# A change to a kernel

A Trainium2 kernel in Tile for eight cores. Each change is traced through the code before it is run; then its result is given, and at the end why.

## The inputs

From the reference program:

~~~python
kernel_name = 'mk_adj_resnorm_d1_adj_r2_c4870f'
_drawn_inputs = setup_float32
def setup_float32(seed: int=0):
    np.random.seed(seed)
    _w = jnp.asarray
    def _rec_inputs():
        import jax
        import jax.numpy as jnp
        _gk = jax.random.key(0)
        x = -0.001547 + 1.001 * jax.random.normal(jax.random.fold_in(_gk, 1), (1354, 64), jnp.float32)
        _w = (1.0 + jnp.arange(1354, dtype=jnp.float32)) ** (-0.5)
        _w = _w / _w.mean()
        _pij = jnp.clip(0.0118168 * _w[:, None] * _w[None, :], 0.0, 1.0)
        _a = jax.random.uniform(jax.random.fold_in(_gk, 2), (1354, 1354)) < _pij
        _a = jnp.logical_or(_a, jnp.eye(1354, dtype=bool))
        _af = _a.astype(jnp.float32)
        _af = _af * jax.random.uniform(jax.random.fold_in(_gk, 3), (1354, 1354), jnp.float32, 0.05, 1)
        adj = _af
        return (x, adj)
    x, adj = _rec_inputs()
    def _L0_gnn_setup():
        import jax, jax.numpy as jnp
        import numpy as np
        def _laplacian(A):
            d = jnp.sum(A, axis=-1)
            dinv = 1.0 / jnp.sqrt(d)
            return A * dinv[:, None] * dinv[None, :]
        def _poly(A, theta):
            t = jax.nn.sigmoid(theta)
            N = A.shape[-1]
            P = jnp.eye(N, dtype=A.dtype)
            seg = P
            for i in range(theta.shape[0]):
                seg = seg @ A
                P = P + seg * t[i]
            return P
        key = jax.random.key(0)
        k1, k2, k3, k4 = jax.random.split(key, 4)
        N, DIN, DOUT, K_CHEB = (2048, 64, 64, 2)
        return {'x': jax.random.normal(k1, (N, DIN), dtype=jnp.float32), 'A': jax.random.uniform(k2, (N, N), dtype=jnp.float32), 'theta': jax.random.normal(k3, (K_CHEB,), dtype=jnp.float32), 'W': jax.random.normal(k4, (DOUT, DIN), dtype=jnp.float32) / np.float32(np.sqrt(DIN)), 'b': jnp.zeros((DOUT,), dtype=jnp.float32), 'k': 4}
    _L0_gnn_all = _L0_gnn_setup()
    _L0_gnn_in = {k: v for k, v in _L0_gnn_all.items() if k in ('theta', 'W', 'b')}
    del _L0_gnn_all
    return {'x': x, 'adj': adj, 'L0_gnn_theta': _L0_gnn_in['theta'], 'L0_gnn_W': _L0_gnn_in['W'], 'L0_gnn_b': _L0_gnn_in['b']}
def setup_float32(seed=0):
    import zlib
    import numpy as np
    out = dict(_drawn_inputs(seed))
    spreads = {'L0_gnn_b': (0.0, 0.1)}
    factors = {'L0_gnn_theta': 64.0}
    for name, (base, spread) in spreads.items():
        noise = np.random.default_rng([zlib.crc32(name.encode()), seed]).standard_normal(out[name].shape)
        drawn = base * np.exp(spread * noise) if base else spread * noise
        out[name] = jnp.asarray(drawn.astype(out[name].dtype))
    for name, factor in factors.items():
        out[name] = (out[name] * factor).astype(out[name].dtype)
    return out
def setup_inputs():
    return {k: jnp.asarray(v).astype(jnp.bfloat16) for k, v in setup_float32(0).items()}
~~~

## The kernel

This version passes the check below.

~~~python
import numpy as np
import concourse.bass as bass
from concourse import mybir
BF = mybir.dt.bfloat16
F32 = mybir.dt.float32
ALU = mybir.AluOpType
ACTF = mybir.ActivationFunctionType
ET = mybir.EngineType
N = 1354
R = 170
NT = 11
NB = 11
HB = (80, 90)
HO = (0, 80)
def region(b, h):
    c, o = (b // 2, b % 2) if b < 6 else ((3, 0), (4, 0), (3, 1), (5, 0), (4, 1))[b - 6]
    return c, o * R + HO[h]
def col(t):
    return 10 if t == 10 else 2 * t if t < 5 else 2 * (t - 5) + 1
CH = [(0, 256), (256, 512), (512, 768), (768, 1024), (1024, 1280), (1280, N)]
def input_shard_spec():
    return {}
def kernel(tc, ins, outs):
    nc = tc.nc
    x, A, theta, W, bias, out = (
        ins["x"], ins["adj"], ins["L0_gnn_theta"], ins["L0_gnn_W"], ins["L0_gnn_b"], outs[0],
    )
    G8 = [list(range(8))]
    sync = mybir.DependencyInfo(mybir.DependencyClass.Sync, mybir.DependencyReason.DATA)
    tab = np.zeros((8, 128, 26), np.float32)
    for r in range(8):
        for m in range(16):
            tab[r, 16 * r + m, m] = 1.0
        for m in range(min(10, 74 - 10 * r)):
            tab[r, 10 * r + m, 16 + m] = 1.0
    tabd = nc.inline_tensor(tab.reshape(1024, 26), name="rank_rows")
    oned = nc.inline_tensor(np.ones((48, 1), np.float32), name="ones")
    pid = nc.sync.partition_id()
    apid = nc.scalar.partition_id()
    with tc.sbuf_pool(name="sb", bufs=1) as sb, tc.psum_pool(name="ps", bufs=2) as pp, tc.psum_pool(name="pT", bufs=1) as pT:
        def ps(shape, dt=F32):
            return pp.tile(shape, dt, tag="ps", name="ps")
        def st(shape, dt, name):
            return sb.tile(shape, dt, name=name)
        Aa = st([128, NT, N], BF, "Aa")
        own = st([96, 2, 128 * NT], BF, "own")
        ATf = st([128, NT * R + 48], BF, "ATf")
        Lf = st([128, NT * R + 48], BF, "Lf")
        AT = ATf[:, 0:NT * R].rearrange("p (t r) -> p t r", r=R)
        L = Lf[:, 0:NT * R].rearrange("p (t r) -> p t r", r=R)
        E = st([128, 26], F32, "E")
        Ed = st([128, 11, 16], F32, "Ed")
        junk = st([96, 2, N], BF, "junk")
        ident = st([128, 128], BF, "ident")
        idf = st([128, 128], F32, "idf")
        zz = st([128, 2 * R], BF, "zz")
        xoT = st([64, 2, 90], BF, "xoT")
        xwo = st([96, 2, 64], BF, "xwo")
        cen = st([64, 64], BF, "cen")
        xW = st([128, NB, 64], BF, "xW")
        Wt = st([64, 64], BF, "Wt")
        WT = st([64, 64], BF, "WT")
        xo = st([96, 2, 64], BF, "xo")
        bb = st([96, 64], BF, "bb")
        xb = st([96, 2, 64], F32, "xb")
        xbm = st([96, 2], F32, "xbm")
        th = st([128, 2], BF, "th")
        tt = st([128, 2], F32, "tt")
        eps = st([96, 1], F32, "eps")
        warm = st([96, 1], F32, "warm")
        sg = [st([128, 2 * R], BF, f"sg{i}") for i in range(3)]
        Gh = [st([128, 2 * R + 48], BF, f"Gh{i}") for i in range(3)]
        xbc = st([96, 2, 64], F32, "xbc")
        sco = st([96, 2], F32, "sco")
        epb = st([96, 2], F32, "epb")
        W6 = (2 * R, 2 * R, 2 * R, 2 * R, 2 * R, R)
        Gt = [st([128, W6[i] + 80], F32, f"G{i}") for i in range(6)]
        St = [st([128, W6[i] + 48], BF, f"S{i}") for i in range(6)]
        dk = st([128, 11], F32, "dk")
        sel = st([66, 11], BF, "sel")
        lk = st([128, 11], F32, "lk")
        rd = st([128, 11], F32, "rd")
        u0 = st([128, 11, 1], BF, "u0")
        yk = st([128, 11], F32, "yk")
        u1 = st([128, 11, 2], BF, "u1")
        yo = st([96, 2], F32, "yo")
        wo = st([96, 2], F32, "wo")
        res = st([96, 2, 64], BF, "res")
        every = st([80, 16, 64], BF, "every")
        every10 = st([40, 2, 64], BF, "every10")
        dp = st([96, 2, 2], F32, "dp")
        dsum = st([96, 2], F32, "dsum")
        sdo = st([96, 2], F32, "sdo")
        sto = st([96, 2], F32, "sto")
        yt = st([96, 2], F32, "yt")
        co = st([96, 2], F32, "co")
        cj = st([128, 11], F32, "cj")
        e = st([128, 11], F32, "e")
        ic3 = st([128, 6, 11], BF, "ic3")
        icS = st([66, 128], BF, "icS")
        icT = st([66, 11, 128], BF, "icT")
        t8 = st([96, 2, 8], F32, "t8")
        top = st([96, 2, 16, 8], F32, "top")
        TT = st([128, 2, 3, 8, 32], F32, "TT")
        cand = st([128, 2, 3, 3, 8], F32, "cand")
        with tc.collective(replica_groups=G8, shared_outs=[dk[:], yk[:], cj[:], xW[:], every[:], every10[:]], sems=6) as cc, \
                tc.manual_schedule(engines={ET.PE, ET.Activation, ET.DVE, ET.SP, ET.Pool}):
            s_d, s_y, s_w, s_o, s_p, s_x = cc.sems
            nc.vector.memset(eps[:], 1e-5)
            nc.vector.memset(xo[:], 0.0)
            nc.scalar.dma_start(out=th[:], in_=theta[:].partition_broadcast(128))
            nc.scalar.activation(warm[:], eps[:], ACTF.Sigmoid)
            def last_rows(dst, src, eng, pid):
                ra = nc.s_assert_within(pid * 10 + 1280, 0, 1350)
                rb = nc.s_assert_within(pid * 10 + 1284 - ((pid + 1) >> 3) * 70, 0, 1348,
                                        skip_runtime_bounds_check_because="10 * rank + 1284, 70 less on rank 7")
                eng.dma_start(out=dst[80:84, 1], in_=src[bass.ds(ra, 4), :])
                eng.dma_start(out=dst[84:90, 1], in_=src[bass.ds(rb, 6), :])
            def load_rows(i, t0=0, t1=10, after=None):
                c0, c1 = CH[i]
                d = nc.sync.dma_start(out=Aa[:, t0:t1, c0:c1],
                                      in_=A[128 * t0:128 * t1, c0:c1].rearrange("(t p) j -> p t j", p=128))
                if after is not None:
                    tc.add_manual_dep(d.ins, after.ins.name, sync,
                                      reason="exchanges go ahead of the rows in the DMA queue")
            def load_last(i, after=None):
                c0, c1 = CH[i]
                d = nc.sync.dma_start(out=Aa[0:74, 10, c0:c1], in_=A[1280:N, c0:c1])
                if after is not None:
                    tc.add_manual_dep(d.ins, after.ins.name, sync,
                                      reason="exchanges go ahead of the rows in the DMA queue")
            Av = A[0:1280, :].rearrange("(b m) j -> b m j", m=128)
            nc.sync.dma_start(out=own[0:80, 0, 0:N], in_=Av[0:5, bass.ds(pid * 16, 16), :])
            nc.scalar.dma_start(out=own[0:80, 1, 0:N], in_=Av[5:10, bass.ds(apid * 16, 16), :])
            last_rows(own[:, :, 0:N], A, nc.sync, pid)
            load_rows(0, 0, 8)
            xv = x[0:1280, :].rearrange("(b m) f -> b m f", m=128)
            for h in range(2):
                nc.sync.dma_start(out=xo[0:80, h], in_=xv[5 * h:5 * h + 5, bass.ds(pid * 16, 16)])
            nc.sync.dma_start(out=E[:], in_=tabd[bass.ds(pid * 128, 128), :])
            nc.gpsimd.memset(ident[:], 0.0)
            nc.gpsimd.affine_select(out=ident[:], in_=ident[:], compare_op=ALU.not_equal, fill=1.0, base=0,
                                    pattern=[[-1, 128]], channel_multiplier=1)
            nc.gpsimd.memset(yk[64:128, 10:11], 0.0)
            nc.gpsimd.memset(cj[64:128, 10:11], 1.0)
            nc.gpsimd.dma_start(out=dk[80:128, 10:11], in_=oned[:, :])
            nc.gpsimd.dma_start(out=Wt[:], in_=W[:, :])
            gpid = nc.gpsimd.partition_id()
            last_rows(xo, x, nc.gpsimd, gpid)
            nc.gpsimd.memset(cen[:], -1.0 / 64)
            nc.gpsimd.affine_select(out=cen[:], in_=cen[:], compare_op=ALU.not_equal, fill=1.0 - 1.0 / 64, base=0,
                                    pattern=[[-1, 64]], channel_multiplier=1)
            nc.vector.memset(zz[:], 0.0)
            nc.vector.memset(own[:, :, N:], 0.0)
            for i in range(4):
                nc.vector.memset(Gt[i][:, W6[i]:], 0.0)
            nc.vector.memset(Gt[3][:, R:R + 8], 0.0)
            nc.vector.memset(Gt[4][:], 0.0)
            nc.vector.memset(Gt[5][:], 0.0)
            for i in range(6):
                nc.vector.memset(St[i][:, W6[i]:], 0.0)
            for i in range(3):
                nc.vector.memset(Gh[i][:, 2 * R:], 0.0)
            nc.vector.memset(dp[:], 0.5)
            nc.vector.memset(ATf[:, NT * R:], 0.0)
            nc.vector.memset(Lf[:, NT * R:], 0.0)
            nc.vector.memset(top[:], 0.0)
            nc.vector.memset(t8[:], 0.0)
            nc.vector.tensor_copy(idf[:], ident[:])
            nc.scalar.activation(tt[:], th[:], ACTF.Sigmoid)
            nc.scalar.activation(warm[:], eps[:], ACTF.Abs_reciprocal_sqrt)
            Tf = [pT.tile([128, 512], F32, tag=f"T{i}", name="T") for i in range(6)]
            Tb = [v[:, 0:2 * R] for v in Tf]
            def pair(v):
                return v.rearrange("p (o r) -> p o r", r=R)
            def t_zero(c):
                nc.tensor.matmul(Tb[c][:], zz[:, 0:128], zz[:], start=True, stop=False, skip_group_check=True)
            for c in (0, 1, 2, 3, 4, 5, 0, 1, 2, 3, 4):
                t_zero(c)
            def own_sum(h, k):
                m = HB[h]
                i = nc.vector.tensor_scalar(junk[0:m, h, 0:k], own[0:m, h, 0:k], 1.0, 0.0, ALU.mult, ALU.add,
                                            accum_out=dp[0:m, h, 0:1])
                nc.scalar.activation(junk[0:m, h, k:N], own[0:m, h, k:N], ACTF.Copy, accum_out=dp[0:m, h, 1:2])
                return i
            def own_t(h, pa, ts):
                m = HB[h]
                return [nc.tensor.transpose(pa[:, k, 0:m], own[0:m, h, 128 * t:128 * t + 128], ident[0:m, 0:m])
                        for k, t in enumerate(ts)]
            v0, v2, v3 = (Tb[c][:].bitcast(BF) for c in (0, 2, 3))
            pa0 = v3[:, 0:640].rearrange("p (t m) -> p t m", m=80)
            pa3 = v0[:, 0:240].rearrange("p (t m) -> p t m", m=80)
            pa2 = v0[:, 240:330].unsqueeze(1)
            own_sum(0, 900)
            own_t(0, pa0, range(8))
            own_t(0, pa3, range(8, 11))
            di = own_sum(1, 900)
            nc.vector.tensor_tensor(dsum[:], dp[:, :, 0], dp[:, :, 1], ALU.add)
            def share_rows(dst, src, sem):
                inc = cc.remote_dma_broadcast_einops(dst[:, 0:10], src[0:80, :], remote_sem=sem,
                                                     repeat="R (b s) f -> S (R s) (b f)", sizes={"s": 16, "b": 5})
                return inc + cc.remote_dma_broadcast_einops(dst[0:80, 10:11], src[80:90, 1:2], remote_sem=sem,
                                                            repeat="R s f -> S (R s) f", sizes={"s": 10})
            inc = share_rows(dk, dsum, s_d)
            cc.wait_inc(s_d, inc, acquire=[dk[:]])
            pa1 = ps([128, 10, 90], BF)
            oi = own_t(1, pa1, range(10))
            own_t(1, pa2, [10])
            nc.vector.tensor_copy(AT[:, 8:, 0:80], pa3)
            nc.vector.tensor_copy(AT[:, 10, 80:R], pa2[:, 0, :])
            nc.vector.tensor_copy(AT[:, 0:8, 0:80], pa0)
            nc.scalar.copy(AT[:, 5:10, 80:R], pa1[:, 5:10])
            nc.vector.tensor_copy(AT[:, 0:5, 80:R], pa1[:, 0:5])
            load_rows(0, 8, 10, oi[4])
            load_last(0)
            load_rows(1, 0, 6)
            for c in range(4):
                t_zero(1)
            t_zero(3)
            t_zero(2)
            def t_init(c):
                o, i = ((pair(Tb[c][:]), AT[:, 2 * c:2 * c + 2, :]) if c < 3 else
                        (pair(Tb[c][:]), AT[:, 6:9:2, :] if c == 3 else AT[:, 7:11:3, :]) if c < 5 else
                        (Tb[5][:, 0:R], AT[:, 9, :]))
                nc.scalar.activation(o, i, ACTF.Copy, scale=tt[:, 0:1])
            def t_diag(*bs):
                c, o = region(bs[0], 0)
                o += 16 * bs[0]
                k = col(bs[0])
                if len(bs) == 1:
                    w = 16 if bs[0] < 10 else 10
                    v, d = Tb[c][:, o:o + w], Ed[:, k, 0:w]
                else:
                    w = region(bs[1], 0)[1] + 16 * bs[1] - o
                    v = Tf[c][:, o:o + 2 * w].rearrange("p (o w) -> p o w", w=w)[:, :, 0:16]
                    d = Ed[:, k:col(bs[1]) + 1:col(bs[1]) - k, :]
                nc.vector.tensor_tensor(v, v, d, ALU.add)
            nc.scalar.activation(u0[:, :, 0], dk[:], ACTF.Abs_reciprocal_sqrt)
            nc.scalar.activation(sdo[:], dsum[:], ACTF.Abs_reciprocal_sqrt)
            nc.vector.reciprocal(rd[:], dk[:])
            nc.scalar.activation(lk[:], rd[:], ACTF.Copy, scale=tt[:, 1:2])
            def scale_rows(eng, t):
                k = slice(col(t), col(t) + 1)
                if eng is nc.scalar:
                    nc.scalar.activation(L[:, t, :], AT[:, t, :], ACTF.Copy, scale=lk[:, k])
                elif eng is nc.gpsimd:
                    eng.tensor_scalar(L[:, t, :], AT[:, t, :], lk[:, k], None, ALU.mult)
                elif t < 2:
                    return eng.tensor_scalar(L[:, t, :], AT[:, t, :], rd[:, k], tt[:, 1:2], ALU.mult, ALU.mult)
                else:
                    return eng.tensor_scalar(L[:, t, :], AT[:, t, :], lk[:, k], None, ALU.mult)
            li = [scale_rows(nc.vector, t) for t in (0, 1, 2, 3, 4, 6, 10)]
            scale_rows(nc.gpsimd, 9)
            scale_rows(nc.scalar, 5)
            def matvec(pv, m, v):
                for h in range(2):
                    for t in range(NT):
                        o = t * R + HO[h]
                        nc.tensor.matmul(pv[:, h], m[:, o:o + 128], v[:, col(t)],
                                         start=False, stop=(t == NT - 1), skip_group_check=True)
            py = Tb[5][:, R:R + 2].unsqueeze(2)
            matvec(py, ATf, u0)
            nc.scalar.copy(yo[:].unsqueeze(2), py[0:96])
            scale_rows(nc.scalar, 8)
            scale_rows(nc.scalar, 7)
            inc = share_rows(yk, yo, s_y)
            cc.wait_inc(s_y, inc, acquire=[yk[:]])
            nc.gpsimd.tensor_tensor(Ed[:, 0:10], E[:, 0:16].unsqueeze(1).to_broadcast([128, 10, 16]),
                                    dk[:, 0:10].unsqueeze(2).to_broadcast([128, 10, 16]), ALU.mult)
            nc.gpsimd.tensor_tensor(Ed[:, 10, 0:10], E[:, 16:26], dk[:, 10:11].to_broadcast([128, 10]), ALU.mult)
            nc.gpsimd.dma_start(out=bb[:], in_=bias[:].partition_broadcast(96))
            nc.gpsimd.memset(sel[:], 0.0)
            for z in range(6):
                nc.gpsimd.affine_select(out=sel[:], in_=sel[:], compare_op=ALU.not_equal, fill=1.0, base=-11 * z,
                                        pattern=[[-1, 11]], channel_multiplier=1)
            nc.vector.tensor_copy(u1[:, :, 0], yk[:])
            nc.vector.tensor_tensor(u1[:, :, 1], yk[:], u1[:, :, 0], ALU.subtract)
            nc.vector.tensor_tensor(sdo[:], sdo[:], dsum[:], ALU.mult)
            nc.vector.tensor_scalar(sto[:], sdo[:], tt[0:96, 0:1], None, ALU.mult)
            for h in range(2):
                nc.vector.scalar_tensor_tensor(yt[:, h:h + 1], yo[:, h:h + 1], sto[:, h:h + 1], dsum[:, h:h + 1], ALU.mult, ALU.add)
            load_rows(1, 6, 10, li[0])
            load_last(1)
            load_rows(2, 0, 5)
            load_rows(2, 5, 10)
            load_last(2)
            def block(b, ts=range(NT), h=None):
                n = 128 if b < 10 else 74
                c, o = region(b, h or 0)
                i0, i1 = (0, R) if h is None else (HO[h], HO[h] + HB[h])
                for t in ts:
                    k = 128 if t < 10 else 74
                    nc.tensor.matmul(Tb[c][0:n, o:o + i1 - i0], Aa[0:k, t, 128 * b:128 * b + n], L[0:k, t, i0:i1],
                                     start=(b == 0 and t == 0), stop=(t == NT - 1), skip_group_check=True)
            block(0, (0,))
            pw = ps([64, 64])
            nc.tensor.matmul(pw[:], Wt[:], cen[:], start=True, stop=True, skip_group_check=True)
            nc.scalar.copy(WT[:], pw[:])
            pxo = ps([64, 2, 90], BF)
            for h in range(2):
                nc.tensor.transpose(pxo[:, h, 0:HB[h]], xo[0:HB[h], h, :], ident[0:HB[h], 0:HB[h]])
            nc.scalar.copy(xoT[:, 0, 0:80], pxo[:, 0, 0:80])
            nc.scalar.copy(xoT[:, 1], pxo[:, 1])
            block(0, (1, 5, 2, 3, 9, 4, 8, 6, 10, 7))
            t_init(1)
            t_init(2)
            block(1, range(4))
            pz = Tb[5][:, R + 8:R + 12].rearrange("p (h z) -> p h z", z=2)
            matvec(pz, Lf, u1)
            pxw = ps([90, 2, 64])
            for h in range(2):
                nc.tensor.matmul(pxw[0:HB[h], h], xoT[:, h, 0:HB[h]], WT[:], start=True, stop=True, skip_group_check=True)
            block(1, range(4, NT))
            t_diag(2, 3)
            nc.vector.tensor_reduce(wo[:], pz[0:96], mybir.AxisListType.X, ALU.add)
            for h in range(2):
                wi = nc.vector.scalar_tensor_tensor(wo[:, h:h + 1], wo[:, h:h + 1], sdo[:, h:h + 1], yt[:, h:h + 1],
                                               ALU.mult, ALU.add)
            nc.scalar.copy(xwo[0:80, 0], pxw[0:80, 0])
            nc.scalar.copy(xwo[0:90, 1], pxw[0:90, 1])
            ci = nc.scalar.activation(co[:], wo[:], ACTF.Abs_reciprocal_sqrt)
            inc = share_rows(cj, co, s_w)
            cc.wait_inc(s_w, inc, acquire=[cj[:]])
            load_rows(3, 0, 5, wi)
            load_rows(3, 5, 10)
            load_last(3)
            load_rows(4, 0, 5)
            load_rows(4, 5, 10)
            load_last(4)
            load_rows(5)
            load_last(5)
            t_init(3)
            t_init(4)
            t_diag(4)
            t_diag(5)
            nc.vector.scalar_tensor_tensor(pair(Tb[0][:]), AT[:, 0:2, :], tt[:, 0:1], pair(Tb[0][:]), ALU.mult, ALU.add)
            t_diag(0, 1)
            block(2)
            block(3)
            nc.vector.reciprocal(e[:], cj[:])
            nc.vector.tensor_scalar(e[:], e[:], -0.5, None, ALU.mult)
            for z in (0, 4):
                nc.vector.tensor_copy(ic3[:, z:z + 2], e[:].unsqueeze(1).to_broadcast([128, 2, 11]))
            nc.vector.tensor_tensor(ic3[:, 2:4], e[:].unsqueeze(1).to_broadcast([128, 2, 11]), ic3[:, 0:2], ALU.subtract)
            t_init(5)
            def icvec():
                pi = ps([66, 128], BF)
                nc.tensor.transpose(pi[:], ic3[:].rearrange("p z c -> p (z c)"), ident[:])
                nc.scalar.copy(icS[:], pi[:])
            def evac(b, h=None):
                c, o = region(b, h or 0)
                n = 128 if b < 10 else 74
                w = R if h is None else HB[h]
                nc.scalar.activation(Gt[c][0:n, o:o + w], Tb[c][0:n, o:o + w], ACTF.Copy, scale=cj[0:n, col(b):col(b) + 1])
            F, Z = 1, 0
            def to_rows(dst, b, h):
                c, o = region(b, h)
                n = 128 if b < 10 else 74
                nc.tensor.matmul(dst, Gt[c][0:n, o:o + HB[h]], idf[0:n, 0:n], start=True, stop=True, is_transpose=True,
                                 skip_group_check=True)
            def squares(c):
                for h in range(2):
                    nc.vector.transpose(TT[:, h, :, 2 * c:2 * c + 2, :].rearrange("p c k b -> p k c b"),
                                        pair(Gt[c][:, HO[h]:HO[h] + 2 * R])[:, :, 0:96].rearrange("p k (c b) -> p k c b", b=32))
            def square(b, hs=(1, 0)):
                for h in hs:
                    c, o = region(b, h)
                    nc.vector.transpose(TT[:, h, :, b, :], Gt[c][:, o:o + 96].rearrange("p (c b) -> p c b", b=32))
            def square_max(p, hs=(1, 0), ks=range(3)):
                k0, k1 = ((0, 4), (4, 6), (6, 8))[p]
                for k in ks:
                    for h in hs:
                        nc.vector.max(cand[:, h, k, p, :], TT[:, h, k, k0:k1, :].rearrange("p k b -> p (k b)"))
            def gather_max():
                P, V, C = nc.gpsimd.tensor_copy, nc.vector.tensor_copy, nc.scalar.copy
                for k, cps in enumerate(((P, P, P, P), (C, V, P, P), (V, V, V, V))):
                    for q in range(4):
                        cps[q](top[32 * k:32 * k + 32, :, 3 * q:3 * q + 3, :], cand[32 * q:32 * q + 32, :, k])
            def centre_own(part):
                p = nc.gpsimd
                if part == 0:
                    p.tensor_tensor(sco[:], wo[:], co[:], ALU.mult)
                    p.tensor_scalar(epb[:], wo[:], 1e-5, None, ALU.mult)
                elif part == 1:
                    p.tensor_tensor(xb[:], xo[:], bb[:].unsqueeze(1).to_broadcast([96, 2, 64]), ALU.add)
                else:
                    p.tensor_scalar(xbm[:], xbm[:], -1.0 / 64, None, ALU.mult)
                    for h in (F, Z):
                        p.tensor_scalar(xbc[:, h], xb[:, h], xbm[:, h:h + 1], sco[:, h:h + 1], ALU.add, ALU.mult)
            def keep_warm(k):
                for c in range(k):
                    nc.tensor.matmul(Tb[c % 4][:], zz[:, 0:128], zz[:], start=False, stop=False, skip_group_check=True)
            def icmask(k0, k1):
                nc.gpsimd.tensor_tensor(icT[:, k0:k1], icS[:].unsqueeze(1).to_broadcast([66, k1 - k0, 128]),
                                        sel[:, k0:k1].unsqueeze(2).to_broadcast([66, k1 - k0, 128]), ALU.mult)
            pr = [None, None]
            def aggregate(b, src, xs, h, last, first=False):
                n = 128 if b < 10 else 74
                c, o = region(b, h)
                m = 128 if h == 0 or src is Gh else HB[h]
                nc.tensor.matmul(pr[h][0:m, :], src[c][0:n, o:o + m], xs[0:n, col(b), :],
                                 start=first, stop=last, skip_group_check=True)
            def early(h):
                m = HB[h]
                for b in range(6):
                    aggregate(b, Gh, xW, h, False, b == 0)
            def spare_rows(b, h, c):
                n = 128 if b < 10 else 74
                g, o = region(b, h)
                v = Tf[c][0:HB[h], 2 * R:2 * R + n]
                nc.tensor.matmul(v, Gt[g][0:n, o:o + HB[h]], idf[0:n, 0:n], start=False, stop=True, is_transpose=True,
                                 skip_group_check=True)
                return v
            def top_of(b, h, v):
                nc.vector.max(top[0:HB[h], h, b + 4, :], v)
            def top_final(h):
                g = slice(0, 14) if h == F else slice(12, 16)
                nc.vector.max(t8[0:HB[h], h, :], top[0:HB[h], h, g].rearrange("p c e -> p (c e)"))
            def top_first(h):
                nc.vector.max(top[0:HB[h], h, 15, :], top[0:HB[h], h, 0:12].rearrange("p c e -> p (c e)"))
            th3 = st([96, 2, 6, 11], BF, "th3")
            thT = st([66, R], BF, "thT")
            pt = [None, None]
            sq = st([96, 2, 64], F32, "sq")
            vs = st([96, 2], F32, "vs")
            rs = st([96, 2], F32, "rs")
            def threshold(h):
                m = HB[h]
                hi = t8[0:m, h, :].bitcast(BF)[:, 7:10:2]
                nc.vector.tensor_copy(th3[0:m, h, 0:4, :].rearrange("p (z v) c -> p z v c", v=2),
                                      hi.unsqueeze(1).unsqueeze(3).to_broadcast([m, 2, 2, 11]))
                nc.vector.tensor_tensor(th3[0:m, h, 4:6, :], t8[0:m, h, 3:5].unsqueeze(2).to_broadcast([m, 2, 11]),
                                        hi.unsqueeze(2).to_broadcast([m, 2, 11]), ALU.subtract)
            def threshold_row(h):
                pt[h] = Tf[2][0:66, 2 * R:2 * R + HB[h]] if h == F else Tf[5][0:66, 2 * R - 80:2 * R]
                nc.tensor.matmul(pt[h], th3[0:HB[h], h, :, :].rearrange("p z c -> p (z c)"), ident[0:HB[h], 0:HB[h]],
                                 start=False, stop=True, skip_group_check=True)
            def threshold_copy(h):
                nc.scalar.copy(thT[:, HO[h]:HO[h] + HB[h]], pt[h][:, 0:HB[h]])
            def compare(h, bs):
                for b in bs:
                    c, o = region(b, h)
                    n = 128 if b < 10 else 74
                    nc.tensor.matmul(Tb[c][0:n, o:o + HB[h]], icT[:, col(b), 0:n], thT[:, HO[h]:HO[h] + HB[h]],
                                     start=False, stop=True, skip_group_check=True)
            def half(v, c, h):
                if c < 5:
                    return pair(v[c][:, 0:2 * R])[:, :, HO[h]:HO[h] + HB[h]]
                return v[c][:, HO[h]:HO[h] + HB[h]]
            def direct(c, h):
                nc.vector.scalar_tensor_tensor(half(St, c, h), half(Tb, c, h), 0.0, half(Gt, c, h), ALU.is_ge, ALU.mult)
            def sign(c, h):
                nc.scalar.activation(half(sg, c, h), half(Tb, c, h), ACTF.Sign)
            def signed(eng, c, h):
                eng.tensor_tensor(half(St, c, h), half(sg, c, h), half(Gh, c, h), ALU.mult)
            def own_part(h):
                m = HB[h]
                nc.tensor.matmul(pr[h], idf[0:m, :], xbc[0:m, h, :], start=False, stop=False, skip_group_check=True)
            def late(h, bs, last=True):
                for b in bs:
                    aggregate(b, St, xW, h, last and b == bs[-1])
            def normalise(h):
                m = HB[h]
                nc.scalar.activation(sq[0:m, h, :], pr[h][0:m], ACTF.Square, accum_out=vs[0:m, h:h + 1])
                nc.scalar.activation(rs[0:m, h:h + 1], vs[0:m, h:h + 1], ACTF.Abs_reciprocal_sqrt, bias=epb[0:m, h:h + 1],
                                     scale=1.0 / 64)
                if h == F:
                    nc.vector.tensor_scalar(res[0:m, h, :], pr[h][0:m], rs[0:m, h:h + 1], None, ALU.mult)
                else:
                    nc.scalar.activation(res[0:m, h, :], pr[h][0:m], ACTF.Copy, scale=rs[0:m, h:h + 1])
            for b in range(4):
                evac(b)
            squares(0)
            centre_own(0)
            centre_own(1)
            nc.vector.tensor_reduce(xbm[:], xb[:], mybir.AxisListType.X, ALU.add)
            centre_own(2)
            t_diag(6, 8)
            t_diag(7)
            block(4)
            squares(1)
            t_diag(10)
            square_max(0)
            t_diag(9)
            nc.scalar.activation(Gh[0][:, 0:2 * R], Gt[0][:, 0:2 * R], ACTF.Copy, scale=0.5)
            nc.scalar.activation(Gh[1][:, 0:2 * R], Gt[1][:, 0:2 * R], ACTF.Copy, scale=0.5)
            block(5)
            evac(4)
            evac(5)
            icvec()
            icmask(0, 9)
            incx = cc.remote_dma_broadcast_einops(xW[:, 0:10].rearrange("p c f -> p (c f)"),
                                                  xwo[0:80].rearrange("p h f -> p (h f)"), remote_sem=s_x,
                                                  repeat="R (b s) f -> S (R s) (b f)", sizes={"s": 16, "b": 5})
            incx += cc.remote_dma_broadcast_einops(xW[0:80, 10], xwo[80:90, 1], remote_sem=s_x,
                                                   repeat="R s f -> S (R s) f", sizes={"s": 10})
            squares(2)
            square_max(1)
            block(6)
            evac(6)
            nc.scalar.activation(Gh[2][:, 0:2 * R], Gt[2][:, 0:2 * R], ACTF.Copy, scale=0.5)
            square(6)
            block(7)
            evac(7)
            square(7)
            square_max(2)
            block(8, h=F)
            evac(8, F)
            block(9, h=F)
            evac(9, F)
            top_of(8, F, spare_rows(8, F, 1))
            block(8, range(5), h=Z)
            block(10, h=F)
            evac(10, F)
            block(8, range(5, NT), h=Z)
            evac(8, Z)
            gather_max()
            icmask(9, 11)
            pn = ps([96, 202])
            to_rows(pn[0:HB[F], 0:128], 9, F)
            block(9, range(5), h=Z)
            to_rows(pn[0:HB[F], 128:202], 10, F)
            top_of(9, F, pn[0:HB[F], :])
            block(9, range(5, NT), h=Z)
            evac(9, Z)
            z8 = spare_rows(8, Z, 0)
            block(10, h=Z)
            evac(10, Z)
            top_final(F)
            top_first(Z)
            threshold(F)
            top_of(8, Z, z8)
            z9 = spare_rows(9, Z, 5)
            top_of(9, Z, z9)
            cc.wait_inc(s_x, incx, acquire=[xW[:]])
            pr[F] = ps([128, 64])
            early(F)
            threshold_row(F)
            threshold_copy(F)
            z10 = spare_rows(10, Z, 4)
            own_part(F)
            top_of(10, Z, z10)
            top_final(Z)
            threshold(Z)
            compare(F, (0, 1, 6, 8, 2, 3, 4, 5, 7, 10, 9))
            pr[Z] = ps([128, 64])
            early(Z)
            threshold_row(Z)
            own_part(Z)
            sign(0, F)
            signed(nc.gpsimd, 0, F)
            sign(1, F)
            signed(nc.gpsimd, 1, F)
            sign(2, F)
            threshold_copy(Z)
            direct(3, F)
            direct(4, F)
            signed(nc.vector, 2, F)
            direct(5, F)
            compare(Z, (6, 8, 0, 1, 2, 3, 7, 10, 4, 5, 9))
            sign(0, Z)
            signed(nc.gpsimd, 0, Z)
            direct(3, Z)
            sign(1, Z)
            sign(2, Z)
            direct(4, Z)
            direct(5, Z)
            signed(nc.vector, 1, Z)
            signed(nc.vector, 2, Z)
            late(F, (6, 8, 7, 10, 0, 1, 4, 5, 9, 2, 3))
            normalise(F)
            late(Z, (6, 8, 7, 10, 9, 0, 1, 2, 3, 4, 5))
            normalise(Z)
            incs = [None, None]
            for h in (F, Z):
                incs[h] = cc.remote_dma_broadcast_einops(every[40 * h:40 * h + 40], res[0:80, h, :], remote_sem=(s_o, s_p)[h],
                                                         repeat="R (b s) f -> S (b R) s f", sizes={"s": 16, "b": 5})
                if h == 1:
                    incs[h] += cc.remote_dma_broadcast_einops(every10[:], res[80:90, h, :], remote_sem=s_p,
                                                              repeat="R (s r) f -> S (R s) r f", sizes={"s": 5})
            ov = out[0:1280, :].rearrange("(p r) f -> p (r f)", r=16)
            ev = every[:].rearrange("p s f -> p (s f)")
            ev10 = every10[:].rearrange("p s f -> p (s f)")
            cc.wait_inc(s_p, incs[1], acquire=[every[40:80], every10[:]])
            nc.sync.dma_start(out=ov[40:80], in_=ev[40:80])
            nc.gpsimd.dma_start(out=out[1280:N, :].rearrange("(p r) f -> p (r f)", r=2), in_=ev10[0:37])
            cc.wait_inc(s_o, incs[0], acquire=[every[0:40]])
            nc.sync.dma_start(out=ov[0:40], in_=ev[0:40])
~~~

## The check

Each version is built for the chip and then run in the instruction-level simulator with its race detector on. The run must end, and the outputs must be finite and agree with the reference within bounds. A version can fail by a data race, a semaphore race, a deadlock, NaN or inf, wrong values, a read of memory that it has not written, or a refusal by the build. The simulator fills memory that was never written with NaN and refuses most reads of bytes that still belong to an earlier tile. Tile gives a tile its slot at its first write; tiles of one tag take their slots in the order in which the code first writes them, while other ready work may be reordered; a deadlock over slots is found when the kernel is built.

## Change 1, to the kernel above

~~~diff
--- before.py
+++ after.py
@@ -77,7 +77,6 @@
         Gt = [st([128, W6[i] + 80], F32, f"G{i}") for i in range(6)]
         St = [st([128, W6[i] + 48], BF, f"S{i}") for i in range(6)]
         dk = st([128, 11], F32, "dk")
-        sel = st([66, 11], BF, "sel")
         lk = st([128, 11], F32, "lk")
         rd = st([128, 11], F32, "rd")
         u0 = st([128, 11, 1], BF, "u0")
@@ -98,8 +97,10 @@
         e = st([128, 11], F32, "e")
         ic3 = st([128, 6, 11], BF, "ic3")
         icS = st([66, 128], BF, "icS")
-        icT = st([66, 11, 128], BF, "icT")
+        icX = st([96, 11, 128], BF, "icX")
         t8 = st([96, 2, 8], F32, "t8")
+        th3 = st([96, 2, 32], BF, "th3")
+        thX = st([96, 2, 96], BF, "thX")
         top = st([96, 2, 16, 8], F32, "top")
         TT = st([128, 2, 3, 8, 32], F32, "TT")
         cand = st([128, 2, 3, 3, 8], F32, "cand")
@@ -166,6 +167,8 @@
             nc.vector.memset(Lf[:, NT * R:], 0.0)
             nc.vector.memset(top[:], 0.0)
             nc.vector.memset(t8[:], 0.0)
+            nc.vector.memset(th3[:], 0.0)
+            nc.vector.memset(thX[:], 0.0)
             nc.vector.tensor_copy(idf[:], ident[:])
             nc.scalar.activation(tt[:], th[:], ACTF.Sigmoid)
             nc.scalar.activation(warm[:], eps[:], ACTF.Abs_reciprocal_sqrt)
@@ -269,10 +272,7 @@
                                     dk[:, 0:10].unsqueeze(2).to_broadcast([128, 10, 16]), ALU.mult)
             nc.gpsimd.tensor_tensor(Ed[:, 10, 0:10], E[:, 16:26], dk[:, 10:11].to_broadcast([128, 10]), ALU.mult)
             nc.gpsimd.dma_start(out=bb[:], in_=bias[:].partition_broadcast(96))
-            nc.gpsimd.memset(sel[:], 0.0)
-            for z in range(6):
-                nc.gpsimd.affine_select(out=sel[:], in_=sel[:], compare_op=ALU.not_equal, fill=1.0, base=-11 * z,
-                                        pattern=[[-1, 11]], channel_multiplier=1)
+            nc.gpsimd.memset(icX[:], 0.0)
             nc.vector.tensor_copy(u1[:, :, 0], yk[:])
             nc.vector.tensor_tensor(u1[:, :, 1], yk[:], u1[:, :, 0], ALU.subtract)
             nc.vector.tensor_tensor(sdo[:], sdo[:], dsum[:], ALU.mult)
@@ -347,6 +347,8 @@
                 pi = ps([66, 128], BF)
                 nc.tensor.transpose(pi[:], ic3[:].rearrange("p z c -> p (z c)"), ident[:])
                 nc.scalar.copy(icS[:], pi[:])
+                for i in range(3):
+                    nc.sync.dma_start(out=icX[32 * i:32 * i + 6], in_=icS[:].rearrange("(z c) m -> z c m", c=11))
             def evac(b, h=None):
                 c, o = region(b, h or 0)
                 n = 128 if b < 10 else 74
@@ -390,9 +392,6 @@
             def keep_warm(k):
                 for c in range(k):
                     nc.tensor.matmul(Tb[c % 4][:], zz[:, 0:128], zz[:], start=False, stop=False, skip_group_check=True)
-            def icmask(k0, k1):
-                nc.gpsimd.tensor_tensor(icT[:, k0:k1], icS[:].unsqueeze(1).to_broadcast([66, k1 - k0, 128]),
-                                        sel[:, k0:k1].unsqueeze(2).to_broadcast([66, k1 - k0, 128]), ALU.mult)
             pr = [None, None]
             def aggregate(b, src, xs, h, last, first=False):
                 n = 128 if b < 10 else 74
@@ -418,30 +417,24 @@
                 nc.vector.max(t8[0:HB[h], h, :], top[0:HB[h], h, g].rearrange("p c e -> p (c e)"))
             def top_first(h):
                 nc.vector.max(top[0:HB[h], h, 15, :], top[0:HB[h], h, 0:12].rearrange("p c e -> p (c e)"))
-            th3 = st([96, 2, 6, 11], BF, "th3")
-            thT = st([66, R], BF, "thT")
-            pt = [None, None]
             sq = st([96, 2, 64], F32, "sq")
             vs = st([96, 2], F32, "vs")
             rs = st([96, 2], F32, "rs")
             def threshold(h):
                 m = HB[h]
                 hi = t8[0:m, h, :].bitcast(BF)[:, 7:10:2]
-                nc.vector.tensor_copy(th3[0:m, h, 0:4, :].rearrange("p (z v) c -> p z v c", v=2),
-                                      hi.unsqueeze(1).unsqueeze(3).to_broadcast([m, 2, 2, 11]))
-                nc.vector.tensor_tensor(th3[0:m, h, 4:6, :], t8[0:m, h, 3:5].unsqueeze(2).to_broadcast([m, 2, 11]),
-                                        hi.unsqueeze(2).to_broadcast([m, 2, 11]), ALU.subtract)
-            def threshold_row(h):
-                pt[h] = Tf[2][0:66, 2 * R:2 * R + HB[h]] if h == F else Tf[5][0:66, 2 * R - 80:2 * R]
-                nc.tensor.matmul(pt[h], th3[0:HB[h], h, :, :].rearrange("p z c -> p (z c)"), ident[0:HB[h], 0:HB[h]],
-                                 start=False, stop=True, skip_group_check=True)
-            def threshold_copy(h):
-                nc.scalar.copy(thT[:, HO[h]:HO[h] + HB[h]], pt[h][:, 0:HB[h]])
+                nc.vector.tensor_copy(th3[0:m, h, 0:4].rearrange("p (z v) -> p z v", v=2),
+                                      hi.unsqueeze(1).to_broadcast([m, 2, 2]))
+                nc.vector.tensor_tensor(th3[0:m, h, 4:6], t8[0:m, h, 3:5], hi, ALU.subtract)
+            def threshold_rows(h):
+                for i in range(3):
+                    r = slice(32 * i, 32 * i + 32)
+                    nc.vector.transpose(thX[r, h, r], th3[r, h, :])
             def compare(h, bs):
                 for b in bs:
                     c, o = region(b, h)
                     n = 128 if b < 10 else 74
-                    nc.tensor.matmul(Tb[c][0:n, o:o + HB[h]], icT[:, col(b), 0:n], thT[:, HO[h]:HO[h] + HB[h]],
+                    nc.tensor.matmul(Tb[c][0:n, o:o + HB[h]], icX[:, col(b), 0:n], thX[:, h, 0:HB[h]],
                                      start=False, stop=True, skip_group_check=True)
             def half(v, c, h):
                 if c < 5:
@@ -488,7 +481,6 @@
             evac(4)
             evac(5)
             icvec()
-            icmask(0, 9)
             incx = cc.remote_dma_broadcast_einops(xW[:, 0:10].rearrange("p c f -> p (c f)"),
                                                   xwo[0:80].rearrange("p h f -> p (h f)"), remote_sem=s_x,
                                                   repeat="R (b s) f -> S (R s) (b f)", sizes={"s": 16, "b": 5})
@@ -515,7 +507,6 @@
             block(8, range(5, NT), h=Z)
             evac(8, Z)
             gather_max()
-            icmask(9, 11)
             pn = ps([96, 202])
             to_rows(pn[0:HB[F], 0:128], 9, F)
             block(9, range(5), h=Z)
@@ -529,30 +520,28 @@
             top_final(F)
             top_first(Z)
             threshold(F)
+            threshold_rows(F)
             top_of(8, Z, z8)
             z9 = spare_rows(9, Z, 5)
             top_of(9, Z, z9)
             cc.wait_inc(s_x, incx, acquire=[xW[:]])
             pr[F] = ps([128, 64])
             early(F)
-            threshold_row(F)
-            threshold_copy(F)
             z10 = spare_rows(10, Z, 4)
             own_part(F)
             top_of(10, Z, z10)
             top_final(Z)
             threshold(Z)
+            threshold_rows(Z)
             compare(F, (0, 1, 6, 8, 2, 3, 4, 5, 7, 10, 9))
             pr[Z] = ps([128, 64])
             early(Z)
-            threshold_row(Z)
             own_part(Z)
             sign(0, F)
             signed(nc.gpsimd, 0, F)
             sign(1, F)
             signed(nc.gpsimd, 1, F)
             sign(2, F)
-            threshold_copy(Z)
             direct(3, F)
             direct(4, F)
             signed(nc.vector, 2, F)
~~~

### Trace

1. The hunks, in the diff's order:
- `sel` and `icT` go. `icX` [96, 11, 128] BF, `th3` [96, 2, 32] BF and `thX` [96, 2, 96] BF come.
- DVE zeroes `th3` and `thX` early.
- The `sel` memset and six `affine_select` calls become one Pool memset of `icX`.
- `icvec` gains three SP DMAs from `icS` into `icX[32 * i:32 * i + 6]`.
- `icmask` and its two calls go.
- `thT`, `pt`, `threshold_row` and `threshold_copy` go. `threshold` writes six columns of `th3`. `threshold_rows` makes three DVE transposes per half.
- `compare` contracts `icX` with `thX` over 96 partitions instead of `icT` with `thT` over 66.
- The call list swaps `threshold_row`/`threshold_copy` for `threshold_rows`.

2. Space. `icX` takes 11·128·2 = 2816 bytes per partition, as `icT` did. New `th3` is 128 bytes against 264, and `thX` is 384 against 340 for `thT`. There is no growth that matters.

3. `threshold(h)`. `t8[0:m, h, :].bitcast(BF)[:, 7:10:2]` picks BF positions 7 and 9, the high halves of fp32 elements 3 and 4, shape [m, 2]. `unsqueeze(1)` broadcast to [m, 2, 2] matches `th3[0:m, h, 0:4]` seen as (z v): columns 0..3 hold hi0, hi1, hi0, hi1. Columns 4 and 5 hold `t8` 3:5 minus hi. This is the old component order with the 11-fold copy removed. Columns 6..31 and rows m..95 keep the zeros of `nc.vector.memset(th3[:], 0.0)`. The shapes fit.

4. `threshold_rows(h)`. At i=0 the slice is 0:32, at i=1 32:64, at i=2 64:96. Source and destination are each 32 partitions by 32 BF columns in SBUF, which is the size of the DVE block transpose. The result is `thX[32i+z, h, 32i+j] = th3[32i+j, h, z]`. Off-diagonal blocks stay zero from the memset. For h=F, m=90, rows 90..95 of `th3` are zero and written. For h=Z, m=80, `thX[:, h, 0:80]` reads blocks 0, 1 and half of 2. No read meets unwritten bytes.

5. Does the block-diagonal contraction equal the old one? For output column c=32i+j the sum runs over partitions 32i+z, giving Σz icX[32i+z, col, n]·th3[c, z] for z=0..5. It matches the old 66-row sum, provided `icX[32i+z, c, m] = icS[11z+c, m]`. The ic3 order (hi, hi, lo, lo, hi, hi) pairs with (hi, hi, hi, hi, lo, lo) as before. Partitions 32i+6..31 of `icX` are zero from the Pool memset. The operands are 96 partitions of BF in SBUF, at most 128 stationary columns and 90 moving columns: legal for TensorE. Correctness thus rests on how `icX` is filled.

6. The fill. The line is `nc.sync.dma_start(out=icX[32 * i:32 * i + 6], in_=icS[:].rearrange("(z c) m -> z c m", c=11))`. The destination is six partitions with rows of 11·128 elements, dim 0 being the partition. The source is an SBUF tensor of 66 partitions with rows of 128 BF, 256 bytes. Rearranged, its pattern is [11 rows, 6], [1 row, 11], [1, 128]. Its second dimension steps a whole partition.

7. Is that a legal way to reach partition 11z+c? The Trainium skill, DMA: Bandwidth & Descriptors, states that an SBUF-side DMA pattern whose non-leading dim steps whole partitions builds and runs but mis-addresses: the partition comes from dim 0 only and later steps run inside that partition's row. The exemption is for a destination walked through a DGE shape register; this is a source with a static shape.

8. By hand under that rule. At z=0, c=0 the DMA reads partition 0, bytes 0..255 of `icS`: right. At z=0, c=1 it should read partition 1, but reads partition 0, bytes 256..511 from the start of `icS`, which belong to whatever lies next. At z=3, c=5 it should read partition 38, but reads partition 33 at byte offset 1280. At z=5, c=10 it should read partition 65, but reads partition 55 at offset 2560..2815. Only c=0 of eleven comes out right, so `col(b)` 1..10, that is, every row block except b=0, gets unrelated values as the threshold coefficients.

9. What follows from it. In `compare`, each block except 0 adds a wrong threshold product to `Tb`. `direct` keeps `Gt` where that sum is at least 0, and `sign` takes its sign, so the retained neighbours change and `res` differs widely. The bytes read lie in another tile; whether they are initialised depends on placement, which the printed lines do not fix. The skill describes no build refusal for this form: the rejection it names is for the plain transposed form only. A simulator that indexes flatly would read partition 11z+c and get right data, which leaves some chance of a pass.

10. Ordering of the DMA. `icS` is written by `nc.scalar.copy(icS[:], pi[:])` just before, and `icX` by the Pool memset earlier. Tile derives RAW and WAW waits from the tile accesses, under `manual_schedule` as well. The first `compare` is far later and reads `icX` through tracked accesses. On the SP queue these DMAs follow `load_last(5)` and precede the output stores; their data needs only work issued earlier, so no cycle forms.

11. Removed work and its waits. `threshold_row` wrote into spare columns of `Tf[2]` and `Tf[5]`; nothing else reads those values. `early(Z)` and `own_part(Z)` keep their order, and each `pr` keeps its `ps` slot. The `start=False` compares still land on columns whose bits the block matmuls set. DVE now runs `threshold_rows(Z)` before `compare(F, ...)`; the transposes write half 0 of `thX` while the matmul reads half 1, and any overlap found by tracking only adds a wait. No PSUM tag or semaphore count changes.

12. Weighing. Arithmetic, zero fill, transposes, space and order close. The one open place is the source view in step 6, which the skill says takes partitions from dim 0 alone. By that rule ten of the eleven coefficient columns are wrong and the top-k mask with them. The likeliest failure is finite wrong output; a read of unwritten or foreign bytes is the neighbouring possibility, and a simulator with flat indexing would let the version pass.

Verdict before the run: it gives wrong values (chance of passing: 40 in 100).

### Result

The version read memory that it had not written, or went out of bounds.

~~~text
concourse.bass_interp.WorkerFailure: Worker process crashed during simulation: 1 (exit code 1), 2 (exit code 1), 3 (exit code 1), 4 (exit code 1), 5 (exit code 1), 6 (exit code 1), 7 (exit code 1), 8 (exit code 1)
Worker 1 raised ValueError: icS_172: access pattern [[1408, 6], [1, 1408]] at element offset 0, with 2-byte elements, spans bytes [0, 2816) of each partition, counted from the tensor's first byte there, but the tensor's bytes there are [0, 256). On trn2 a run past the end does not wrap into the next partition: it lands on whatever is allocated after the tensor in the same one. Keep the access inside the tensor, or allocate one tensor that covers the whole range
(The other workers' errors are in this exception's `raised`, and on stderr.)
~~~

## Trying a fix

Step 7 found this fault: the source view of `icS` in `icvec` moves by partition in a later dimension. Six starts of 1408 elements give bytes [0, 2816), while a row of `icS` holds 128 BF, [0, 256). A repair must put component z of column c on partition 32i+z without that view.

~~~diff
--- before.py
+++ after.py
@@ -97,5 +97,4 @@
         e = st([128, 11], F32, "e")
         ic3 = st([128, 6, 11], BF, "ic3")
-        icS = st([66, 128], BF, "icS")
         icX = st([96, 11, 128], BF, "icX")
         t8 = st([96, 2, 8], F32, "t8")
@@ -345,9 +344,10 @@
             t_init(5)
             def icvec():
-                pi = ps([66, 128], BF)
-                nc.tensor.transpose(pi[:], ic3[:].rearrange("p z c -> p (z c)"), ident[:])
-                nc.scalar.copy(icS[:], pi[:])
-                for i in range(3):
-                    nc.sync.dma_start(out=icX[32 * i:32 * i + 6], in_=icS[:].rearrange("(z c) m -> z c m", c=11))
+                for k0, k1 in ((0, 8), (8, 11)):
+                    pi = ps([6, k1 - k0, 128], BF)
+                    for k in range(k0, k1):
+                        nc.tensor.transpose(pi[:, k - k0, :], ic3[:, :, k], ident[:])
+                    for i in range(3):
+                        nc.scalar.copy(icX[32 * i:32 * i + 6, k0:k1, :], pi[:])
             def evac(b, h=None):
                 c, o = region(b, h or 0)
~~~

Each transpose of `ic3[:, :, k]` puts the six components of one column on partitions 0..5, and three copies carry them to 0, 32 and 64, so no view crosses partitions. Eight columns fill 2048 bytes, exactly one bank. The second `pi` takes the other `ps` slot, and both are free again before `pn` and `pr`. Risks are the strided transpose input and a fault in the unrun `thX` path; neither shows one by reading. Chance of passing: 85 in 100.

The patched version passed the check.

The run confirms the patch, though the patched version was not run on a chip. It cures the fault: all copies into `icX` keep partitions in dim 0. It gives up the three SP DMAs and `icS` for eleven transposes and six ScalarE copies. One phrase of the try is false, "Six starts of 1408 elements give bytes [0, 2816)": the six are partitions, and one run of 1408 2-byte elements gives the span.

## Why change 1 failed

Only dim 0 of an SBUF-side pattern chooses partitions, and a run past the end of a row does not wrap into the next partition. The message says the second half; the Trainium skill's DMA page says both, and exempts from the first only a destination walked through a DGE shape register. Before the change `icS` was read with its 66 partitions in dim 0.

A chip would be harmed: the skill page measured on trn2 that such bytes come from whatever follows the tensor. This kernel was not run on one.

The trace in hindsight. Steps 6 to 8 found the place and their arithmetic stands: partition 55 at offsets 2560..2815 is the end of the span that the message gives. The wrong turn is in step 9: it went on to wrong values in `res`, although the step itself saw that the bytes "lie in another tile". Nothing was done with the extent, which is out of bounds on the shapes alone and is met at the DMA, before any `compare`. Step 12 repeats this, ranking "finite wrong output" first although it can only appear later. Like step 9 it leans on a simulator with flat indexing that no printed line supports; the message shows the simulator counts bytes per partition. That such a pattern builds did not rule out a bounds error in the run.

The arithmetic of steps 3 to 5 is borne out as far as the patched version passed with `threshold`, `threshold_rows` and `compare` unchanged.

To carry over. When a DMA's SBUF side is rearranged so that a later dim steps partitions and its whole rows merge into one run, as in the message's [[1408, 6], [1, 1408]], multiply out the run per partition and compare it with the tensor's own bytes there; if it is longer, forecast an out-of-bounds access before wrong values.
